# A change to a kernel

A Trainium2 kernel in Tile. Each change is traced through the code before it is run; then its result is given, and at the end why.

## The kernel

This version passes the check below. Parts that the changes do not touch are left out, as marked.

~~~python
from contextlib import ExitStack
import concourse.bass as bass
import concourse.tile as tile
from concourse import mybir
from concourse.bass import ts
from concourse.masks import make_identity
from concourse._compat import with_exitstack
FP = mybir.dt.float32
I32 = mybir.dt.int32
AF = mybir.ActivationFunctionType
ALU = mybir.AluOpType
AX = mybir.AxisListType
PSUM = bass.MemoryType.PSUM
P = 128
EPS = 1e-5
L2_EPS = 1e-12
HEADS = 16
SCALE = 16.0
ROOT_SCALE = 4.0
FAR = -3.0e38
@with_exitstack
def tile_adaln_attention_moe(
# ... lines 23 to 36 left out
):
    nc = tc.nc
    B, N, D = x.shape
    DC = D // P
    T = B * N
    NT = T // P
    TPB = N // P
    HID = wq.shape[1]
    DH = HID // HEADS
    QB = 512
    QT = QB // P
    NBLK = T // QB
    NJ = N // P
    PAIR = 2
    E = router.shape[1]
    I2 = w1.shape[2]
    I = I2 // 2
    FC = E * I // P
    IR = I - P
    TOP = 2
    SETS = ((0, (NBLK - 1) * QT), ((NBLK - 1) * QT, NT))
    def tiles_for(n):
        return (TOP * n * P + E * (P - 1)) // P
    NM = [tiles_for(t1 - t0) for t0, t1 in SETS]
    MOST = max(t1 - t0 for t0, t1 in SETS)
    xt = x.rearrange("b (t p) d -> p (b t) d", p=P)
    ot = out.rearrange("b (t p) d -> p (b t) d", p=P)
    const = ctx.enter_context(tc.tile_pool(name="const", bufs=1))
    keep = ctx.enter_context(tc.tile_pool(name="keep", bufs=1))
    xs = keep.tile([P, NT, D], FP, name="xs")
    hT = keep.tile([P, NT, DC, P], FP, name="hT")
    rows = hT.rearrange("p t c q -> p t (c q)")
    chosen = keep.tile([P, NT, TOP, E], FP, name="chosen")
    share = keep.tile([P, NT, TOP], FP, name="share")
    place = keep.tile([P, NT, TOP], FP, name="place")
    place_i = keep.tile([P, NT, TOP], I32, name="place_i")
    at_w1 = [keep.tile([P, n], I32, name=f"at_w1_{i}") for i, n in enumerate(NM)]
    at_w2 = [keep.tile([P, n], I32, name=f"at_w2_{i}") for i, n in enumerate(NM)]
    wkv_sb = const.tile([P, DC, 2 * DH], FP, name="wkv_sb")
    wq_sb = const.tile([P, DC, HID], FP, tag="wq", name="wq_sb")
    wout_sb = const.tile([P, HEADS, D], FP, name="wout_sb")
    rt_sb = const.tile([P, DC, E], FP, name="rt_sb")
    cT_sb = const.tile([P, DC, B], FP, name="cT_sb")
    gn_col = const.tile([P, DC], FP, name="gn_col")
    wmod_sb = keep.tile([P, DC, 6 * D], FP, tag="w1", name="wmod_sb")
    wmod_in = wmod.rearrange("(c p) n -> p c n", p=P)
    wq_in = wq.rearrange("(c p) n -> p c n", p=P)
    nc.sync.dma_start(out=cT_sb, in_=cT.rearrange("(c p) b -> p c b", p=P))
    for t in range(PAIR):
        nc.sync.dma_start(out=xs[:, t, :], in_=xt[:, t, :])
    nc.sync.dma_start(out=wmod_sb[:, :, : 2 * D], in_=wmod_in[:, :, : 2 * D])
    for t in range(PAIR, QT):
        nc.sync.dma_start(out=xs[:, t, :], in_=xt[:, t, :])
    nc.sync.dma_start(out=gn_col, in_=g_norm.rearrange("(c p) -> p c", p=P))
    nc.sync.dma_start(out=wkv_sb, in_=wkv.rearrange("(c p) n -> p c n", p=P))
    nc.sync.dma_start(out=wq_sb[:, :, :QB], in_=wq_in[:, :, :QB])
    for t in range(QT, TPB):
        nc.sync.dma_start(out=xs[:, t, :], in_=xt[:, t, :])
    nc.sync.dma_start(out=wq_sb[:, :, QB:], in_=wq_in[:, :, QB:])
    nc.sync.dma_start(out=wmod_sb[:, :, 2 * D :], in_=wmod_in[:, :, 2 * D :])
    nc.sync.dma_start(out=xs[:, TPB:, :], in_=xt[:, TPB:, :])
    nc.sync.dma_start(out=wout_sb, in_=wout.rearrange("(h p) n -> p h n", p=P))
    nc.sync.dma_start(out=rt_sb, in_=router.rearrange("(c p) e -> p c e", p=P))
    ident = const.tile([P, P], FP, name="ident")
    make_identity(nc, ident)
    ones = const.tile([P, P], FP, name="ones")
    nc.vector.memset(ones, 1.0)
    before = const.tile([P, P], FP, name="before")
    nc.gpsimd.affine_select(
        before, ones, [[1, P]], ALU.is_gt, 0.0, base=0, channel_multiplier=-1
    )
    counts = const.tile([P, NM[0]], FP, name="counts")
    for m in range(NM[0]):
        nc.vector.memset(counts[:, m : m + 1], float(m))
    minus_half = const.tile([P, QT], FP, name="minus_half")
    nc.vector.memset(minus_half, -0.5)
    rank = const.tile([P, E], FP, name="rank")
    for e in range(E):
        nc.vector.memset(rank[:, e : e + 1], float(E - e))
    one_ca = const.tile([P, B, D], FP, name="one_ca")
    sa = const.tile([P, B, D], FP, name="sa")
    gg = const.tile([P, B, D], FP, name="gg")
    gb = const.tile([P, B, D], FP, name="gb")
    one_cb = const.tile([P, D], FP, name="one_cb")
    sb = const.tile([P, D], FP, name="sb")
    def rsqrt(out, src, scale, add):
        nc.gpsimd.tensor_scalar(out, src, scale, add, ALU.mult, ALU.add)
        nc.gpsimd.tensor_tensor(out, out, minus_half[:, : out.shape[1]], ALU.pow)
    def statistics(pool, rows, n, name):
        mv = pool.tile([P, QT, 2], FP, tag="mv", name=f"mv_{name}")[:, :n, :]
        for i, row in enumerate(rows):
            st = pool.tile([P, 6], FP, tag="st", name=f"st_{name}_{i}")
            nc.vector.bn_stats(st, row)
            nc.vector.bn_aggr(mv[:, i, :], st)
        rs = pool.tile([P, QT], FP, tag="rs", name=f"rs_{name}")[:, :n]
        rsqrt(rs, mv[:, :, 1], 1.0, EPS)
        return mv, rs
    dram = ctx.enter_context(tc.tile_pool(name="dram", bufs=1, space=bass.MemoryType.DRAM))
    sorted_x = [dram.tile([n * P, D], FP, name=f"sorted_x{i}") for i, n in enumerate(NM)]
    sorted_y = [dram.tile([n * P, D], FP, name=f"sorted_y{i}") for i, n in enumerate(NM)]
    mx = ctx.enter_context(tc.tile_pool(name="mx", bufs=4))
    with ExitStack() as attn:
        big = attn.enter_context(tc.tile_pool(name="big", bufs=1))
        work = attn.enter_context(tc.tile_pool(name="work", bufs=2))
        small = attn.enter_context(tc.tile_pool(name="small", bufs=4))
        ps_s = attn.enter_context(tc.tile_pool(name="ps_s", bufs=3, space=PSUM))
        ps_o = attn.enter_context(tc.tile_pool(name="ps_o", bufs=2, space=PSUM))
        ps_m = attn.enter_context(tc.tile_pool(name="ps_m", bufs=3, space=PSUM))
        gout_bc = work.tile([P, QT, D], FP, tag="proj", name="gout_bc", bufs=1)[:, 0, :]
        nc.sync.dma_start(out=gout_bc, in_=g_out.partition_broadcast(P))
        sc = small.tile([P, DC, B], FP, tag="sc", name="sc", bufs=1)
        nc.scalar.activation(sc, cT_sb, AF.Silu)
        scb = work.tile([P, DC, B, P], FP, tag="scb", name="scb", bufs=1)
        nc.vector.tensor_copy(scb, sc.unsqueeze(3).to_broadcast([P, DC, B, P]))
        def mod_row(b, lo, n, name):
            ps = ps_m.tile([P, 2 * D], FP, tag="mm", name=f"{name}_{b}")
            for c in range(DC):
                nc.tensor.matmul(
                    ps[:, :n],
                    scb[:, c, b, :],
                    wmod_sb[:, c, lo : lo + n],
                    start=(c == 0),
                    stop=(c == DC - 1),
                )
            return ps
        def modulate_in(b):
            ps = mod_row(b, 0, 2 * D, "s_c")
            nc.vector.tensor_scalar(one_ca[:, b, :], ps[:, D:], 1.0, None, ALU.add)
            nc.scalar.copy(sa[:, b, :], ps[:, :D])
        def gate(dst, b, lo, name):
            ps = mod_row(b, lo, D, name)
            g = work.tile([P, D], FP, tag="h", name=f"g_{name}{b}")
            nc.vector.tensor_copy(g, ps[:, :D])
            mag = work.tile([P, D], FP, tag="z", name=f"mag_{name}{b}")
            nc.vector.scalar_tensor_tensor(mag, g, -1.0, g, ALU.mult, ALU.max)
            nc.vector.tensor_scalar(mag, mag, 0.25, None, ALU.max)
            nc.vector.tensor_scalar(g, g, 0.0, 2.0, ALU.is_ge, ALU.mult)
            nc.vector.scalar_tensor_tensor(dst, g, -1.0, mag, ALU.add, ALU.mult)
        def gate_a(b):
            gate(gg[:, b, :], b, 2 * D, "ga")
            nc.vector.tensor_tensor(gg[:, b, :], gg[:, b, :], gout_bc, ALU.mult)
        def gate_b(b):
            gate(gb[:, b, :], b, 5 * D, "gb")
        def modulate_moe(b):
            ps = mod_row(b, 3 * D, 2 * D, "s_b")
            nc.vector.tensor_scalar(one_cb, ps[:, D:], 1.0, None, ALU.add)
            nc.scalar.copy(sb, ps[:, :D])
        def clear_sorted():
            zero = work.tile([P, D], FP, tag="h", name="zero")
            nc.vector.memset(zero, 0.0)
            for n, to in zip(NM, sorted_x):
                nc.sync.dma_start(
                    out=to.rearrange("(m p) d -> p m d", p=P),
                    in_=zero.unsqueeze(1).to_broadcast([P, n, D]),
                )
        w1_at = []
        def load_w1():
            w1_sb = keep.tile([P, E, DC, I2], FP, tag="w1", name="w1_sb")
            w1_in = w1.rearrange("(c p) e i -> p e c i", p=P)
            for c in range(DC):
                nc.sync.dma_start(out=w1_sb[:, :, c, :], in_=w1_in[:, :, c, :])
            w1_at.append(w1_sb)
        def load_w2():
            w2s = const.tile([P, E, 2, D], FP, tag="wq", name="w2s")
            w2_in = w2.rearrange("(e i) n -> i e n", i=I)
            nc.gpsimd.memset(w2s[:, :, 1, :], 0.0)
            nc.sync.dma_start(out=w2s[:, :, 0, :], in_=w2_in[:P])
            nc.sync.dma_start(out=w2s[:IR, :, 1, :], in_=w2_in[P:])
            w1_at.append(w2s)
        kT = big.tile([P, T], FP, name="kT")
        vs = big.tile([P, NT, DH], FP, name="vs")
        def normalised(src, n, scale, name):
            sq = work.tile([P, n, DH], FP, tag="sq", name=f"sq_{name}", bufs=1)
            rn = small.tile([P, n], FP, tag="rn", name=f"rn_{name}")
            nc.scalar.activation(sq, src, AF.Square)
            nc.vector.tensor_reduce(rn, sq, AX.X, ALU.add)
            rsqrt(rn, rn, 1.0 / ROOT_SCALE**2, L2_EPS / (scale * ROOT_SCALE) ** 2)
            vn = work.tile([P, n, DH], FP, tag=f"vn{n}", name=f"vn_{name}")
            nc.vector.tensor_tensor(
                vn, src, rn.unsqueeze(2).to_broadcast([P, n, DH]), ALU.mult
            )
            return vn
        z_of, kn_of = {}, {}
        def norm_in(t, h, mv, rs, i):
            b = t // TPB
            nc.vector.scalar_tensor_tensor(
                h, xs[:, t, :], mv[:, i, 0:1], one_ca[:, b, :], ALU.subtract, ALU.mult
            )
            nc.vector.scalar_tensor_tensor(
                h, h, rs[:, i : i + 1], sa[:, b, :], ALU.mult, ALU.add
            )
        def norm_again(t, h, mv, rs, i):
            z = work.tile([P, D], FP, tag="z", name=f"z_{t}")
            nc.vector.tensor_scalar(
                z, h, mv[:, i, 0:1], rs[:, i : i + 1], ALU.subtract, ALU.mult
            )
            z_of[t] = z
        def key_value(t, pool, tag):
            z = z_of.pop(t)
            tp = ps_m.tile([P, DC, P], FP, tag="mm", name=f"tp_{t}")
# ... lines 237 to 242 left out
            kv = pool.tile([P, 2, DH], FP, tag=tag, name=f"kv_{t}")
# ... lines 244 to 253 left out
        def normalised_keys(tiles, kvs):
            rn = small.tile([P, QT], FP, tag="rn", name=f"rnk_{tiles[0]}")[:, : len(tiles)]
            for i, kv in enumerate(kvs):
                sq = work.tile([P, HG, DH], FP, tag="sq", name=f"sqk_{tiles[i]}", bufs=1)
                nc.scalar.activation(sq[:, 0, :], kv[:, 0, :], AF.Square, accum_out=rn[:, i : i + 1])
            rsqrt(rn, rn, 1.0 / ROOT_SCALE**2, L2_EPS / ROOT_SCALE**2)
            for i, kv in enumerate(kvs):
                kn = work.tile([P, DH], FP, tag="vn1", name=f"vnk_{tiles[i]}")
                nc.vector.tensor_scalar(kn, kv[:, 0, :], rn[:, i : i + 1], None, ALU.mult)
                kn_of[tiles[i]] = kn
        def prep_norm(t):
            mv, rs = statistics(small, [xs[:, t, :]], 1, f"p{t}")
            h = work.tile([P, D], FP, tag="h", name=f"h_{t}")
            norm_in(t, h, mv, rs, 0)
            mv, rs = statistics(small, [h], 1, f"n{t}")
            norm_again(t, h, mv, rs, 0)
        def prep_kv(t):
            normalised_keys([t], [key_value(t, ps_m, "mm")])
        def prep_key(t):
            kp = ps_m.tile([P, P], FP, tag="mm", name=f"kp_{t}")
            nc.tensor.transpose(kp, kn_of.pop(t), ident)
            nc.scalar.copy(kT[:, ts(t, P)], kp)
        HG = QB // DH
        NG = HEADS // HG
        CW = P // HG
        class Queries:
            def __init__(self, blk):
                self.blk = blk
                self.groups = []
                self.units = [(g, i) for g in range(NG) for i in range(QT)]
                self.made = []
            def make(self, pool=ps_m, tag="mm"):
                g, i = self.units.pop(0)
                q = pool.tile([P, HG, DH], FP, tag=tag, name=f"q_{self.blk}_{i}_{g}")
# ... lines 288 to 296 left out
            def turn(self, only_act=False):
                g, i, qn = self.made.pop(0)
                tp = ps_m.tile([P, HG, P], FP, tag="mm", name=f"qp_{self.blk}_{i}_{g}")
                for j in range(HG):
                    nc.tensor.transpose(tp[:, j, :], qn[:, j, :], ident)
                if i == 0:
                    self.groups.append(
                        big.tile([P, HG, QB], FP, tag="qT", name=f"qT_{self.blk}_{g}", bufs=NG + 1)
                    )
                dst = self.groups[g][:, :, ts(i, P)]
                if i % 2 and not only_act:
                    nc.vector.tensor_copy(dst, tp)
                else:
                    nc.scalar.copy(dst, tp)
            def head(self, h):
                return self.groups[h // HG][:, h % HG, :]
        def attention(blk, q, steps, besides):
# ... lines 314 to 316 left out
            def score(h, j):
                s = ps_s.tile([P, QB], FP, tag="s", name=f"s_{blk}_{h}_{j}")
                nc.tensor.matmul(
                    s, kT[:, ts(b * NJ + j, P)], q.head(h), start=True, stop=True
                )
                p = work.tile([P, QB], FP, tag="p", name=f"p_{blk}_{h}_{j}", bufs=4)
                nc.scalar.activation(p, s, AF.Exp)
                probs[h, j] = p
            def gather(h, j):
                p = probs.pop((h, j))
                if j == 0:
                    outs[h] = ps_o.tile([P, QB], FP, tag="o", name=f"o_{blk}_{h}")
                    sums[h] = work.tile(
                        [P, QB], FP, tag="sum", name=f"sum_{blk}_{h}", bufs=HG + 1
                    )
                    probs[h] = p
                nc.tensor.matmul(
                    outs[h], vs[:, b * NJ + j, :], p, start=(j == 0), stop=(j == NJ - 1)
                )
                if j:
                    first = probs.pop(h) if j == 1 else sums[h]
                    nc.vector.tensor_tensor(sums[h], first, p, ALU.add)
                if j == NJ - 1:
                    nc.scalar.copy(q.head(h), outs.pop(h))
            def close(h0):
                den = ps_m.tile([P, QB], FP, tag="mm", name=f"den_{blk}_{h0}")
# ... lines 343 to 350 left out
                rden = work.tile([P, QB], FP, tag="rden", name=f"rden_{blk}_{h0}", bufs=1)
                nc.vector.reciprocal(rden, den)
                spread = dram.tile([HG, QB], FP, tag="rden", name=f"spread_{blk}_{h0}", bufs=2)
                nc.sync.dma_start(out=spread, in_=rden[::CW, :])
                for i in range(HG):
                    wide = work.tile(
# ... lines 357 to 362 left out
            AHEAD = 2
# ... lines 364 to 375 left out
        def project(blk, q, last):
            o = work.tile([P, QT, D], FP, tag="proj", name=f"proj_{blk}", bufs=1)
            def heads(ps, i, lo, hi):
                for h in range(lo, hi):
                    nc.tensor.matmul(
                        ps,
                        q.head(h)[:, ts(i, P)],
                        wout_sb[:, h, :],
                        start=(h == 0),
                        stop=(h == HEADS - 1),
                    )
            first = HEADS - HG
            ps = [ps_m.tile([P, D], FP, tag="mm", name=f"pr_{blk}_{i}") for i in range(2)]
            heads(ps[0], 0, 0, 3)
            last()
            heads(ps[0], 0, 3, first)
            heads(ps[1], 1, 0, first)
            for i in range(2):
                heads(ps[i], i, first, HEADS)
                nc.scalar.copy(o[:, i, :], ps[i])
            for i in range(2, QT):
                ps = ps_m.tile([P, D], FP, tag="mm", name=f"pr_{blk}_{i}")
                heads(ps, i, 0, HEADS)
                nc.scalar.copy(o[:, i, :], ps)
            return o
        class Settle:
            def __init__(self, blk, o):
                self.blk, self.o = blk, o
                self.ls = keep.tile([P, QT, E], FP, tag="ls", name=f"ls_{blk}")
                self.pools(work, small, ps_m, "mm")
            def pools(self, wide, small, psum, tag):
                self.wide, self.small, self.psum, self.tag = wide, small, psum, tag
            def residual(self):
                blk, o = self.blk, self.o
                b = blk * QB // N
                t0 = blk * QT
                mv, rs = statistics(small, [o[:, i, :] for i in range(QT)], QT, f"o{blk}")
                for i in range(QT):
                    nc.vector.tensor_scalar(
                        o[:, i, :], o[:, i, :], mv[:, i, 0:1], rs[:, i : i + 1],
                        ALU.subtract, ALU.mult,
                    )
                    nc.vector.tensor_tensor(o[:, i, :], o[:, i, :], gg[:, b, :], ALU.mult)
                at = xs[:, t0 : t0 + QT, :]
                nc.vector.tensor_tensor(at, at, o, ALU.add)
            def norms(self):
                blk = self.blk
                self.mv, self.rs = statistics(
                    self.small, [xs[:, blk * QT + i, :] for i in range(QT)], QT, f"x{blk}"
                )
            def logits(self, i):
                t = self.blk * QT + i
                row = rows[:, t, :]
                nc.vector.scalar_tensor_tensor(
                    row, xs[:, t, :], self.mv[:, i, 0:1], one_cb, ALU.subtract, ALU.mult
                )
                nc.vector.scalar_tensor_tensor(
                    row, row, self.rs[:, i : i + 1], sb, ALU.mult, ALU.add
                )
                tp = self.psum.tile([P, DC, P], FP, tag=self.tag, name=f"tp2_{t}")
                for c in range(DC):
                    nc.tensor.transpose(tp[:, c, :], row[:, ts(c, P)], ident)
                rT = self.wide.tile([P, DC, P], FP, tag="h", name=f"rT_{t}")
                nc.scalar.copy(rT, tp)
                lg = self.psum.tile([P, E], FP, tag=self.tag, name=f"lg_{t}")
                for c in range(DC):
                    nc.tensor.matmul(
                        lg, rT[:, c, :], rt_sb[:, c, :], start=(c == 0), stop=(c == DC - 1)
                    )
                nc.vector.tensor_copy(self.ls[:, i, :], lg)
            def weights(self):
                blk, ls = self.blk, self.ls
                t0 = blk * QT
                def wide(a):
                    return a.unsqueeze(2).to_broadcast([P, QT, E])
                def largest(k):
                    m = self.small.tile([P, QT], FP, tag="m", name=f"m_{blk}_{k}")
                    at = chosen[:, t0 : t0 + QT, k, :]
                    nc.vector.tensor_reduce(m, ls, AX.X, ALU.max)
                    nc.vector.tensor_tensor(at, ls, wide(m), ALU.is_equal)
                    nc.vector.tensor_tensor(
                        at, at, rank.unsqueeze(1).to_broadcast([P, QT, E]), ALU.mult
                    )
                    r = self.small.tile([P, QT], FP, tag="r", name=f"r_{blk}_{k}")
                    nc.vector.tensor_reduce(r, at, AX.X, ALU.max)
                    nc.vector.tensor_tensor(at, at, wide(r), ALU.is_equal)
                    return m, at
                m1, at1 = largest(0)
                nc.vector.scalar_tensor_tensor(ls, at1, FAR, ls, ALU.mult, ALU.add)
                m2, at2 = largest(1)
                p1, e2 = share[:, t0 : t0 + QT, 0], share[:, t0 : t0 + QT, 1]
                nc.vector.tensor_tensor(e2, m2, m1, ALU.subtract)
                nc.scalar.activation(e2, e2, AF.Exp)
                nc.vector.tensor_scalar(p1, e2, 1.0, None, ALU.add)
                nc.vector.reciprocal(p1, p1)
                nc.vector.tensor_tensor(e2, e2, p1, ALU.mult)
        filled = [keep.tile([P, E], FP, name=f"filled_{i}") for i in range(len(SETS))]
        for f in filled:
            nc.vector.memset(f, 0.0)
        end = keep.tile([P, E], FP, name="end")
        filled_in = filled
        def count(blk, filled, work, psum, tag):
            t0 = blk * QT
            n = QT * TOP
            pairs = chosen[:, t0 : t0 + QT].rearrange("p t k e -> p (t k) e")
            ps = psum.tile([P, 2, n, E], FP, tag=tag, name=f"count_{blk}")
            for i, m in enumerate((before, ones)):
                nc.tensor.matmul(
                    ps[:, i].rearrange("p n e -> p (n e)"),
                    m,
                    pairs.rearrange("p n e -> p (n e)"),
                    start=True,
                    stop=True,
                )
            own = work.tile([P, n, E], FP, tag="z", name=f"own_{blk}")
            for i in range(n):
                nc.vector.tensor_tensor(own[:, i], ps[:, 0, i], filled, ALU.add)
                nc.vector.tensor_tensor(filled, filled, ps[:, 1, i], ALU.add)
            nc.vector.tensor_tensor(own, own, pairs, ALU.mult)
            nc.vector.tensor_reduce(
                place[:, t0 : t0 + QT].rearrange("p t k -> p (t k)"), own, AX.X, ALU.add
            )
        def bases(i, work):
            t0, t1 = SETS[i]
            filled = filled_in[i]
            over = work.tile([P, E, MOST], FP, tag="z", name=f"over_{i}")
            nc.vector.tensor_scalar(
                over, counts[:, :MOST].unsqueeze(1).to_broadcast([P, E, MOST]), float(P), None, ALU.mult
            )
            nc.vector.tensor_tensor(
                over, filled.unsqueeze(2).to_broadcast([P, E, MOST]), over, ALU.is_gt
            )
            nc.vector.tensor_reduce(filled, over, AX.X, ALU.add)
            nc.vector.tensor_copy(end[:, 0:1], filled[:, 0:1])
            for e in range(1, E):
                nc.vector.tensor_tensor(
                    end[:, e : e + 1], end[:, e - 1 : e], filled[:, e : e + 1], ALU.add
                )
            nc.vector.tensor_tensor(filled, end, filled, ALU.subtract)
            nc.vector.tensor_scalar(filled, filled, float(P), None, ALU.mult)
            n = (t1 - t0) * TOP
            base = work.tile([P, n, E], FP, tag="h", name=f"base_{i}")
            nc.vector.tensor_tensor(
                base,
                chosen[:, t0:t1].rearrange("p t k e -> p (t k) e"),
                filled.unsqueeze(1).to_broadcast([P, n, E]),
                ALU.mult,
            )
            first = work.tile([P, n], FP, tag="z", name=f"first_{i}")
            nc.vector.tensor_reduce(first, base, AX.X, ALU.add)
            nc.vector.tensor_tensor(
                place_i[:, t0:t1].rearrange("p t k -> p (t k)"),
                place[:, t0:t1].rearrange("p t k -> p (t k)"),
                first,
                ALU.add,
            )
            n = NM[i]
            past = work.tile([P, n, E], FP, tag="h", name=f"past_{i}")
            nc.vector.tensor_tensor(
                past,
                counts[:, :n].unsqueeze(2).to_broadcast([P, n, E]),
                end.unsqueeze(1).to_broadcast([P, n, E]),
                ALU.is_ge,
            )
            owner = work.tile([P, n], FP, tag="z", name=f"owner_{i}")
            nc.vector.tensor_reduce(owner, past, AX.X, ALU.add)
            nc.vector.tensor_scalar(owner, owner, float(E - 1), None, ALU.min)
            nc.vector.tensor_scalar(at_w1[i], owner, float(DC * I2), None, ALU.mult)
            nc.vector.tensor_scalar(at_w2[i], owner, float(2 * D), None, ALU.mult)
        def scatter(to, n, i, t):
            nc.gpsimd.indirect_dma_start(
                out=sorted_x[i],
                out_offset=bass.IndirectOffsetOnAxis(ap=to[:, n : n + 1], axis=0),
                in_=rows[:, t, :],
                in_offset=None,
            )
        def scatter_some(n0, n):
            to = work.tile([P, HG, DH], I32, tag="sq", name=f"to_{n0}", bufs=1)[:, 0, :n]
            nc.vector.tensor_copy(to, place_i.rearrange("p t k -> p (t k)")[:, n0 : n0 + n])
            for i in range(n):
                scatter(to, i, 0, (n0 + i) // TOP)
        def warm(n, name):
            ps = ps_m.tile([P, QB], FP, tag="mm", name=f"warm_{name}")
            for _ in range(n):
                nc.tensor.matmul(
                    ps.rearrange("p (a b) -> p a b", b=P),
                    ones,
                    ones.unsqueeze(1).to_broadcast([P, QB // P, P]),
                    start=True,
                    stop=True,
                )
        q = Queries(0)
        pairs = [list(range(t, t + PAIR)) for t in range(0, QT, PAIR)]
        first = [statistics(small, [xs[:, t, :] for t in ts2], PAIR, f"p{ts2[0]}") for ts2 in pairs]
        warm(3, "a")
        modulate_in(0)
        warm(5, "b")
        second, hs = [], {}
        for ts2, (mv, rs) in zip(pairs, first):
            both = work.tile([P, QB], FP, tag="p", name=f"h_{ts2[0]}", bufs=4)
            for i, t in enumerate(ts2):
                hs[t] = both[:, ts(i, D)]
                norm_in(t, hs[t], mv, rs, i)
            second.append(statistics(small, [hs[t] for t in ts2], PAIR, f"n{ts2[0]}"))
        for n, (ts2, (mv, rs)) in enumerate(zip(pairs, second)):
# ... lines 581 to 592 left out
        HALF = NJ // 2
        settle = None
        for blk in range(NBLK):
# ... lines 596 to 601 left out
            def at(h, j, f, *a):
                besides[h * NJ + j].append(lambda: f(*a))
# ... lines 604 to 609 left out
            if settle is not None:
                for i in range(QT):
                    at(1 + i, 2, settle.logits, i)
                at(1 + QT, 2, settle.weights)
                at(1 + QT, 4, count, blk - 1, filled[0], work, ps_m, "mm")
            if blk == 0:
                for i, t in enumerate(range(QT, TPB)):
                    at(0, i, prep_norm, t)
                    at(0, i + 1, prep_kv, t)
# ... lines 619 to 629 left out
            if blk == NBLK - 1:
                at(QT + 2, 2, bases, 0, work)
                for n in range(TOP * SETS[0][1] // 3):
                    at(QT + 3 + n, 3, scatter_some, 3 * n, 3)
                at(HEADS - HG + 1, 0, load_w2)
            for t in range(TPB, NT):
                h = 8 + t - TPB
                if blk == 0:
                    at(h, 1, prep_norm, t)
                    at(h, 3, prep_kv, t)
                    at(h, 6, prep_key, t)
            last = attention(blk, q, steps, besides)
            settle = Settle(blk, project(blk, q, last))
            settle.residual()
            if after is not None:
                settle.norms()
            q = after
        w1_sb, w2s = w1_at
    with ExitStack() as moe:
        mg = moe.enter_context(tc.tile_pool(name="mg", bufs=3))
        ms = moe.enter_context(tc.tile_pool(name="ms", bufs=2))
        my = moe.enter_context(tc.tile_pool(name="my", bufs=4))
        ps_u = moe.enter_context(tc.tile_pool(name="ps_u", bufs=3, space=PSUM))
        ps_t = moe.enter_context(tc.tile_pool(name="ps_t", bufs=3, space=PSUM))
        ps_y = moe.enter_context(tc.tile_pool(name="ps_y", bufs=2, space=PSUM))
        TURNS = 3
        acts = [mg.tile([P, 2 * P], FP, name=f"sact_{i}", bufs=1) for i in range(TURNS)]
        for a in acts:
            nc.gpsimd.memset(a[:, I:], 0.0)
        w1_flat = w1_sb.rearrange("p e c i -> p (e c i)")
        w2_flat = w2s.rearrange("p e c d -> p (e c d)")
        last = (E - 1) * DC * I2
        class Sorted:
            def __init__(self, i, m):
                self.i, self.at = i, m
                self.m = m + sum(NM[:i])
                self.x = mx.tile([P, D], FP, tag="x", name=f"x_{self.m}")
                nc.sync.dma_start(out=self.x, in_=sorted_x[i][ts(m, P), :])
            def turn(self):
                m = self.m
                tp = ps_t.tile([P, DC, P], FP, tag="t", name=f"xp_{m}")
                for c in range(DC):
                    nc.tensor.transpose(tp[:, c, :], self.x[:, ts(c, P)], ident)
                self.xT = mg.tile([P, DC, P], FP, tag="xT", name=f"xT_{m}")
                if m % 2:
                    nc.vector.tensor_copy(self.xT, tp)
                else:
                    nc.scalar.copy(self.xT, tp)
            def up(self):
                m = self.m
                at = nc.values_load(
                    at_w1[self.i][0:1, self.at : self.at + 1],
                    engines=[mybir.EngineType.PE],
                    min_val=0,
                    max_val=last,
                    skip_runtime_bounds_check_because="the expert's number is clamped",
                )
                u = ps_u.tile([P, I2], FP, tag="u", name=f"su_{m}")
                for c in range(DC):
                    nc.tensor.matmul(
                        u,
                        self.xT[:, c, :],
                        w1_flat[:, c * I2 :][:, bass.ds(at, I2)],
                        start=(c == 0),
                        stop=(c == DC - 1),
                    )
                g = mg.tile([P, I], FP, tag="g", name=f"sg_{m}")
                nc.scalar.activation(g, u[:, :I], AF.Silu)
                self.act = acts[m % TURNS]
                nc.vector.tensor_tensor(self.act[:, :I], g, u[:, I:], ALU.mult)
            def turn_back(self):
                m = self.m
                tp = ps_t.tile([P, 2, P], FP, tag="t", name=f"ap_{m}")
                for c in range(2):
                    nc.tensor.transpose(tp[:, c, :], self.act[:, ts(c, P)], ident)
                self.actT = mg.tile([P, 2, P], FP, tag="sactT", name=f"sactT_{m}")
                if m % 2:
                    nc.scalar.copy(self.actT, tp)
                else:
                    nc.vector.tensor_copy(self.actT, tp)
            def down(self):
                m = self.m
                at = nc.values_load(
                    at_w2[self.i][0:1, self.at : self.at + 1],
                    engines=[mybir.EngineType.PE],
                    min_val=0,
                    max_val=(E - 1) * 2 * D,
                    skip_runtime_bounds_check_because="the expert's number is clamped",
                )
                y = ps_y.tile([P, D], FP, tag="y", name=f"sy_{m}")
                for c in range(2):
                    nc.tensor.matmul(
                        y,
                        self.actT[:, c, :],
                        w2_flat[:, c * D :][:, bass.ds(at, D)],
                        start=(c == 0),
                        stop=(c == 1),
                    )
                ysb = mg.tile([P, D], FP, tag="ysb", name=f"ysb_{m}")
                if m % 2:
                    nc.scalar.copy(ysb, y)
                else:
                    nc.vector.tensor_copy(ysb, y)
                nc.sync.dma_start(out=sorted_y[self.i][ts(self.at, P), :], in_=ysb)
        def gather(t):
            i = 0 if t < SETS[0][1] else 1
            ys = []
            for k in range(TOP):
                y = my.tile([P, D], FP, tag=f"y{k}", name=f"y{k}_{t}")
                nc.gpsimd.indirect_dma_start(
                    out=y,
                    out_offset=None,
                    in_=sorted_y[i],
                    in_offset=bass.IndirectOffsetOnAxis(ap=place_i[:, t, k : k + 1], axis=0),
                )
                ys.append(y)
            return ys
        def combine(t, ys):
            nc.scalar.activation(ys[0], ys[0], AF.Copy, scale=share[:, t, 0:1])
            nc.vector.scalar_tensor_tensor(
                ys[0], ys[1], share[:, t, 1:2], ys[0], ALU.mult, ALU.add
            )
            res = my.tile([P, D], FP, tag="res", name=f"res_{t}", bufs=2)
            nc.vector.tensor_tensor(res, ys[0], gb[:, t // TPB, :], ALU.mult)
            nc.vector.tensor_tensor(res, res, xs[:, t, :], ALU.add)
            nc.sync.dma_start(out=ot[:, t, :], in_=res)
        settle.pools(mg, ms, ps_t, "t")
        tiles = [None] * sum(NM)
        gathered = []
        LAG = 4
        for m in range(sum(NM) + LAG):
            if m < NM[0]:
                tiles[m] = Sorted(0, m)
            elif m < len(tiles):
                tiles[m] = Sorted(1, m - NM[0])
            if m < len(tiles):
                tiles[m].turn()
            if 0 <= m - 1 < len(tiles):
                tiles[m - 1].up()
            if 0 <= m - 3 < len(tiles):
                tiles[m - 3].turn_back()
            if 0 <= m - LAG < len(tiles):
                tiles[m - LAG].down()
            if m == 1:
                settle.norms()
            elif 2 <= m < 2 + QT:
                settle.logits(m - 2)
            elif m == 2 + QT:
                settle.weights()
            elif m == 3 + QT:
                count(NBLK - 1, filled[1], mg, ps_t, "t")
            elif m == 4 + QT:
                bases(1, mg)
            elif m == 5 + QT:
                for t in range(*SETS[1]):
                    for k in range(TOP):
                        scatter(place_i[:, t], k, 1, t)
            t = m - NM[0] - LAG
            if 0 <= t < SETS[0][1]:
                gathered.append((t, gather(t)))
            if t >= 2 and gathered:
                combine(*gathered.pop(0))
        while gathered:
            combine(*gathered.pop(0))
        for t in range(*SETS[1]):
            gathered.append((t, gather(t)))
        while gathered:
            combine(*gathered.pop(0))
_OUT = ((2, 1024, 256), "float32")
def kernel(**inputs):
    import numpy as np
    import concourse.bacc as bacc
    from concourse.bass_utils import run_bass_kernel_spmd
    w2 = np.asarray(inputs["L0_ffn_w2"])
    laid = [
        ("x", inputs["L0_attn_x"]),
        ("g_norm", inputs["L0_attn_g_norm"]),
        ("wq", inputs["L0_attn_Wq"]),
        ("wkv", inputs["L0_attn_Wkv"]),
        ("wout", inputs["L0_attn_Wout"]),
        ("g_out", inputs["L0_attn_g_out"]),
        ("router", np.asarray(inputs["L0_ffn_router_w"]).T),
        ("w1", np.asarray(inputs["L0_ffn_w1"]).transpose(2, 0, 1)),
        ("w2", w2.transpose(0, 2, 1).reshape(-1, w2.shape[1])),
        ("cT", np.asarray(inputs["L0_c"]).T),
        ("wmod", inputs["L0_wmod"]),
    ]
    nc = bacc.Bacc("TRN2", target_bir_lowering=False, num_devices=1)
    arrays, args = {}, []
    for name, a in laid:
        a = np.ascontiguousarray(a)
        arrays[f"in_{name}_dram"] = a
        args.append(
            nc.dram_tensor(
                f"in_{name}_dram", a.shape, mybir.dt.from_np(a.dtype), kind="ExternalInput"
            ).ap()
        )
    shape, dtype = _OUT
    args.append(
        nc.dram_tensor(
            "out_dram", shape, mybir.dt.from_np(np.dtype(dtype)), kind="ExternalOutput"
        ).ap()
    )
    with tile.TileContext(nc) as tc:
        tile_adaln_attention_moe(tc, *args)
    r = run_bass_kernel_spmd(nc, [arrays], core_ids=[0])
    return r.results[0]["out_dram"]
~~~

## The check

Each version is built for the chip and then run in the instruction-level simulator with its race detector on. The run must end, and the outputs must be finite and agree with the reference within bounds. A version can fail by a data race, a semaphore race, a deadlock, NaN or inf, wrong values, a read of memory that it has not written, or a refusal by the build. The simulator fills memory that was never written with NaN and refuses most reads of bytes that still belong to an earlier tile. Tile gives a tile its slot at its first write; tiles of one tag take their slots in the order in which the code first writes them, while other ready work may be reordered; a deadlock over slots is found when the kernel is built.

## Change 1, to the kernel above

~~~diff
--- before.py
+++ after.py
@@ -64,12 +64,14 @@
     const = ctx.enter_context(tc.tile_pool(name="const", bufs=1))
     keep = ctx.enter_context(tc.tile_pool(name="keep", bufs=1))
     xs = keep.tile([P, NT, D], FP, name="xs")
-    hT = keep.tile([P, NT, DC, P], FP, name="hT")
-    rows = hT.rearrange("p t c q -> p t (c q)")
+    WEIGHT, TO, BATCH, ROW = D, D + 1, D + 2, D + 4
+    rows = keep.tile([P, NT, ROW], FP, name="rows")
+    hT = rows[:, :, :D].rearrange("p t (c q) -> p t c q", q=P)
     chosen = keep.tile([P, NT, TOP, E], FP, name="chosen")
-    share = keep.tile([P, NT, TOP], FP, name="share")
+    share = keep.tile([P, NT], FP, name="share")
     place = keep.tile([P, NT, TOP], FP, name="place")
     place_i = keep.tile([P, NT, TOP], I32, name="place_i")
+    second_to = keep.tile([P, NT], I32, name="second_to")
     at_w1 = [keep.tile([P, n], I32, name=f"at_w1_{i}") for i, n in enumerate(NM)]
     at_w2 = [keep.tile([P, n], I32, name=f"at_w2_{i}") for i, n in enumerate(NM)]
     wkv_sb = const.tile([P, DC, 2 * DH], FP, name="wkv_sb")
@@ -110,6 +112,20 @@
         nc.vector.memset(counts[:, m : m + 1], float(m))
     minus_half = const.tile([P, QT], FP, name="minus_half")
     nc.vector.memset(minus_half, -0.5)
+    for i, (t0, t1) in enumerate(SETS):
+        first_to = rows[:, t0:t1, TO].bitcast(I32)
+        nc.gpsimd.iota(
+            second_to[:, t0:t1], [[TOP * P, t1 - t0]], base=0, channel_multiplier=TOP
+        )
+        nc.vector.tensor_copy(first_to, second_to[:, t0:t1])
+        nc.vector.tensor_scalar(second_to[:, t0:t1], second_to[:, t0:t1], 1, None, ALU.add)
+    for b in range(B):
+        nc.vector.memset(rows[:, b * TPB : (b + 1) * TPB, BATCH:], float(b))
+    empty_to = const.tile([P, len(SETS)], I32, name="empty_to")
+    for i, (t0, t1) in enumerate(SETS):
+        nc.gpsimd.iota(
+            empty_to[:, i : i + 1], [[0, 1]], base=TOP * (t1 - t0) * P, channel_multiplier=1
+        )
     rank = const.tile([P, E], FP, name="rank")
     for e in range(E):
         nc.vector.memset(rank[:, e : e + 1], float(E - e))
@@ -132,9 +148,13 @@
         rsqrt(rs, mv[:, :, 1], 1.0, EPS)
         return mv, rs
     dram = ctx.enter_context(tc.tile_pool(name="dram", bufs=1, space=bass.MemoryType.DRAM))
-    sorted_x = [dram.tile([n * P, D], FP, name=f"sorted_x{i}") for i, n in enumerate(NM)]
-    sorted_y = [dram.tile([n * P, D], FP, name=f"sorted_y{i}") for i, n in enumerate(NM)]
-    mx = ctx.enter_context(tc.tile_pool(name="mx", bufs=4))
+    sorted_x = [dram.tile([n * P, ROW], FP, name=f"sorted_x{i}") for i, n in enumerate(NM)]
+    results = [
+        dram.tile([(TOP * (t1 - t0) + 1) * P, D], FP, name=f"results{i}")
+        for i, (t0, t1) in enumerate(SETS)
+    ]
+    EARLY = 3
+    mx = ctx.enter_context(tc.tile_pool(name="mx", bufs=1))
     with ExitStack() as attn:
         big = attn.enter_context(tc.tile_pool(name="big", bufs=1))
         work = attn.enter_context(tc.tile_pool(name="work", bufs=2))
@@ -182,12 +202,13 @@
             nc.vector.tensor_scalar(one_cb, ps[:, D:], 1.0, None, ALU.add)
             nc.scalar.copy(sb, ps[:, :D])
         def clear_sorted():
-            zero = work.tile([P, D], FP, tag="h", name="zero")
-            nc.vector.memset(zero, 0.0)
-            for n, to in zip(NM, sorted_x):
+            for i, (n, to) in enumerate(zip(NM, sorted_x)):
+                zero = work.tile([P, ROW], FP, tag="h", name=f"zero_{i}")
+                nc.vector.memset(zero, 0.0)
+                nc.vector.tensor_copy(zero[:, TO : TO + 1].bitcast(I32), empty_to[:, i : i + 1])
                 nc.sync.dma_start(
                     out=to.rearrange("(m p) d -> p m d", p=P),
-                    in_=zero.unsqueeze(1).to_broadcast([P, n, D]),
+                    in_=zero.unsqueeze(1).to_broadcast([P, n, ROW]),
                 )
         w1_at = []
         def load_w1():
@@ -405,19 +426,23 @@
                 self.pools(work, small, ps_m, "mm")
             def pools(self, wide, small, psum, tag):
                 self.wide, self.small, self.psum, self.tag = wide, small, psum, tag
-            def residual(self):
+            def of_outputs(self):
+                o = self.o
+                self.mv, self.rs = statistics(
+                    small, [o[:, i, :] for i in range(QT)], QT, f"o{self.blk}"
+                )
+            def residual(self, i0, i1):
                 blk, o = self.blk, self.o
                 b = blk * QB // N
                 t0 = blk * QT
-                mv, rs = statistics(small, [o[:, i, :] for i in range(QT)], QT, f"o{blk}")
-                for i in range(QT):
+                for i in range(i0, i1):
                     nc.vector.tensor_scalar(
-                        o[:, i, :], o[:, i, :], mv[:, i, 0:1], rs[:, i : i + 1],
+                        o[:, i, :], o[:, i, :], self.mv[:, i, 0:1], self.rs[:, i : i + 1],
                         ALU.subtract, ALU.mult,
                     )
                     nc.vector.tensor_tensor(o[:, i, :], o[:, i, :], gg[:, b, :], ALU.mult)
-                at = xs[:, t0 : t0 + QT, :]
-                nc.vector.tensor_tensor(at, at, o, ALU.add)
+                at = xs[:, t0 + i0 : t0 + i1, :]
+                nc.vector.tensor_tensor(at, at, o[:, i0:i1, :], ALU.add)
             def norms(self):
                 blk = self.blk
                 self.mv, self.rs = statistics(
@@ -425,7 +450,7 @@
                 )
             def logits(self, i):
                 t = self.blk * QT + i
-                row = rows[:, t, :]
+                row = rows[:, t, :D]
                 nc.vector.scalar_tensor_tensor(
                     row, xs[:, t, :], self.mv[:, i, 0:1], one_cb, ALU.subtract, ALU.mult
                 )
@@ -463,7 +488,7 @@
                 m1, at1 = largest(0)
                 nc.vector.scalar_tensor_tensor(ls, at1, FAR, ls, ALU.mult, ALU.add)
                 m2, at2 = largest(1)
-                p1, e2 = share[:, t0 : t0 + QT, 0], share[:, t0 : t0 + QT, 1]
+                p1, e2 = rows[:, t0 : t0 + QT, WEIGHT], share[:, t0 : t0 + QT]
                 nc.vector.tensor_tensor(e2, m2, m1, ALU.subtract)
                 nc.scalar.activation(e2, e2, AF.Exp)
                 nc.vector.tensor_scalar(p1, e2, 1.0, None, ALU.add)
@@ -542,18 +567,21 @@
             nc.vector.tensor_scalar(owner, owner, float(E - 1), None, ALU.min)
             nc.vector.tensor_scalar(at_w1[i], owner, float(DC * I2), None, ALU.mult)
             nc.vector.tensor_scalar(at_w2[i], owner, float(2 * D), None, ALU.mult)
-        def scatter(to, n, i, t):
+        def scatter(to, i, t):
             nc.gpsimd.indirect_dma_start(
                 out=sorted_x[i],
-                out_offset=bass.IndirectOffsetOnAxis(ap=to[:, n : n + 1], axis=0),
+                out_offset=bass.IndirectOffsetOnAxis(ap=to, axis=0),
                 in_=rows[:, t, :],
                 in_offset=None,
             )
-        def scatter_some(n0, n):
-            to = work.tile([P, HG, DH], I32, tag="sq", name=f"to_{n0}", bufs=1)[:, 0, :n]
-            nc.vector.tensor_copy(to, place_i.rearrange("p t k -> p (t k)")[:, n0 : n0 + n])
+        def scatter_some(k, t, n):
+            to = work.tile([P, HG, DH], I32, tag="sq", name=f"to_{k}_{t}", bufs=1)[:, 0, :n]
+            nc.vector.tensor_copy(to, place_i[:, t : t + n, k])
             for i in range(n):
-                scatter(to, i, 0, (n0 + i) // TOP)
+                scatter(to[:, i : i + 1], 0, t + i)
+        def choose_second(t0, t1):
+            nc.gpsimd.tensor_copy(rows[:, t0:t1, WEIGHT], share[:, t0:t1])
+            nc.gpsimd.tensor_copy(rows[:, t0:t1, TO].bitcast(I32), second_to[:, t0:t1])
         def warm(n, name):
             ps = ps_m.tile([P, QB], FP, tag="mm", name=f"warm_{name}")
             for _ in range(n):
@@ -629,8 +657,11 @@
                 at(9, 0, load_w1)
             if blk == NBLK - 1:
                 at(QT + 2, 2, bases, 0, work)
-                for n in range(TOP * SETS[0][1] // 3):
-                    at(QT + 3 + n, 3, scatter_some, 3 * n, 3)
+                times = [(k, t) for k in range(TOP) for t in range(0, SETS[0][1], 3)]
+                for n, (k, t) in enumerate(times):
+                    if k and not t:
+                        at(QT + 3 + n, 2, choose_second, *SETS[0])
+                    at(QT + 3 + n, 3, scatter_some, k, t, 3)
                 at(HEADS - HG + 1, 0, load_w2)
             for t in range(TPB, NT):
                 h = 8 + t - TPB
@@ -640,8 +671,9 @@
                     at(h, 6, prep_key, t)
             last = attention(blk, q, steps, besides)
             settle = Settle(blk, project(blk, q, last))
-            settle.residual()
+            settle.of_outputs()
             if after is not None:
+                settle.residual(0, QT)
                 settle.norms()
             q = after
         w1_sb, w2s = w1_at
@@ -659,11 +691,19 @@
         w1_flat = w1_sb.rearrange("p e c i -> p (e c i)")
         w2_flat = w2s.rearrange("p e c d -> p (e c d)")
         last = (E - 1) * DC * I2
+        RING = 12
+        PRE = 7
+        FETCH = sum(NM) - 1 - PRE
+        def row_buffer(name):
+            return mg.tile([P, TOP * D], FP, tag="x", name=name, bufs=RING)
         class Sorted:
             def __init__(self, i, m):
                 self.i, self.at = i, m
                 self.m = m + sum(NM[:i])
-                self.x = mx.tile([P, D], FP, tag="x", name=f"x_{self.m}")
+                if self.m < EARLY:
+                    self.x = mx.tile([P, ROW], FP, name=f"x_{self.m}")
+                else:
+                    self.x = row_buffer(f"x_{self.m}")[:, :ROW]
                 nc.sync.dma_start(out=self.x, in_=sorted_x[i][ts(m, P), :])
             def turn(self):
                 m = self.m
@@ -671,10 +711,7 @@
                 for c in range(DC):
                     nc.tensor.transpose(tp[:, c, :], self.x[:, ts(c, P)], ident)
                 self.xT = mg.tile([P, DC, P], FP, tag="xT", name=f"xT_{m}")
-                if m % 2:
-                    nc.vector.tensor_copy(self.xT, tp)
-                else:
-                    nc.scalar.copy(self.xT, tp)
+                nc.scalar.copy(self.xT, tp)
             def up(self):
                 m = self.m
                 at = nc.values_load(
@@ -703,10 +740,7 @@
                 for c in range(2):
                     nc.tensor.transpose(tp[:, c, :], self.act[:, ts(c, P)], ident)
                 self.actT = mg.tile([P, 2, P], FP, tag="sactT", name=f"sactT_{m}")
-                if m % 2:
-                    nc.scalar.copy(self.actT, tp)
-                else:
-                    nc.vector.tensor_copy(self.actT, tp)
+                nc.scalar.copy(self.actT, tp)
             def down(self):
                 m = self.m
                 at = nc.values_load(
@@ -725,76 +759,90 @@
                         start=(c == 0),
                         stop=(c == 1),
                     )
-                ysb = mg.tile([P, D], FP, tag="ysb", name=f"ysb_{m}")
-                if m % 2:
-                    nc.scalar.copy(ysb, y)
-                else:
-                    nc.vector.tensor_copy(ysb, y)
-                nc.sync.dma_start(out=sorted_y[self.i][ts(self.at, P), :], in_=ysb)
-        def gather(t):
+                ysb = mg.tile([P, D], FP, tag="ysb", name=f"ysb_{m}", bufs=4)
+                nc.vector.scalar_tensor_tensor(
+                    ysb, y, self.x[:, WEIGHT : WEIGHT + 1], self.gate, ALU.mult, ALU.mult
+                )
+                nc.gpsimd.indirect_dma_start(
+                    out=results[self.i],
+                    out_offset=bass.IndirectOffsetOnAxis(
+                        ap=self.x[:, TO : TO + 1].bitcast(I32), axis=0
+                    ),
+                    in_=ysb,
+                    in_offset=None,
+                )
+            def gates(self):
+                if self.i:
+                    self.gate = gb[:, B - 1, :]
+                    return
+                self.gate = mg.tile([P, D], FP, tag="gate", name=f"gate_{self.m}")
+                nc.vector.scalar_tensor_tensor(
+                    self.gate, gb_more, self.x[:, BATCH : BATCH + 1], gb[:, 0, :],
+                    ALU.mult, ALU.add,
+                )
+        def fetch(t):
             i = 0 if t < SETS[0][1] else 1
-            ys = []
-            for k in range(TOP):
-                y = my.tile([P, D], FP, tag=f"y{k}", name=f"y{k}_{t}")
-                nc.gpsimd.indirect_dma_start(
-                    out=y,
-                    out_offset=None,
-                    in_=sorted_y[i],
-                    in_offset=bass.IndirectOffsetOnAxis(ap=place_i[:, t, k : k + 1], axis=0),
-                )
-                ys.append(y)
-            return ys
-        def combine(t, ys):
-            nc.scalar.activation(ys[0], ys[0], AF.Copy, scale=share[:, t, 0:1])
-            nc.vector.scalar_tensor_tensor(
-                ys[0], ys[1], share[:, t, 1:2], ys[0], ALU.mult, ALU.add
-            )
-            res = my.tile([P, D], FP, tag="res", name=f"res_{t}", bufs=2)
-            nc.vector.tensor_tensor(res, ys[0], gb[:, t // TPB, :], ALU.mult)
+            at = t - SETS[i][0]
+            y = row_buffer(f"y_{t}").rearrange("p (k d) -> p k d", k=TOP)
+            nc.sync.dma_start(
+                out=y,
+                in_=results[i][TOP * at * P : TOP * (at + 1) * P, :].rearrange(
+                    "(p k) d -> p k d", k=TOP
+                ),
+            )
+            return y
+        def combine(t, y):
+            res = my.tile([P, D], FP, tag="res", name=f"res_{t}")
+            nc.vector.tensor_tensor(res, y[:, 0, :], y[:, 1, :], ALU.add)
             nc.vector.tensor_tensor(res, res, xs[:, t, :], ALU.add)
             nc.sync.dma_start(out=ot[:, t, :], in_=res)
         settle.pools(mg, ms, ps_t, "t")
-        tiles = [None] * sum(NM)
-        gathered = []
+        gb_more = mg.tile([P, D], FP, name="gb_more", bufs=1)
+        nc.vector.tensor_tensor(gb_more, gb[:, 1, :], gb[:, 0, :], ALU.subtract)
+        which = [(i, m) for i, n in enumerate(NM) for m in range(n)]
+        tiles = []
+        fetched = []
         LAG = 4
-        for m in range(sum(NM) + LAG):
-            if m < NM[0]:
-                tiles[m] = Sorted(0, m)
-            elif m < len(tiles):
-                tiles[m] = Sorted(1, m - NM[0])
+        for m in range(len(which) + LAG):
+            while len(tiles) < min(m + 1 + PRE, len(which)):
+                tiles.append(Sorted(*which[len(tiles)]))
             if m < len(tiles):
                 tiles[m].turn()
             if 0 <= m - 1 < len(tiles):
                 tiles[m - 1].up()
             if 0 <= m - 3 < len(tiles):
+                tiles[m - 3].gates()
                 tiles[m - 3].turn_back()
             if 0 <= m - LAG < len(tiles):
                 tiles[m - LAG].down()
-            if m == 1:
+            if m < QT:
+                settle.residual(m, m + 1)
+            elif m == QT:
                 settle.norms()
-            elif 2 <= m < 2 + QT:
-                settle.logits(m - 2)
-            elif m == 2 + QT:
+            elif QT < m <= 2 * QT:
+                settle.logits(m - QT - 1)
+            elif m == 2 * QT + 1:
                 settle.weights()
-            elif m == 3 + QT:
+            elif m == 2 * QT + 2:
                 count(NBLK - 1, filled[1], mg, ps_t, "t")
-            elif m == 4 + QT:
+            elif m == 2 * QT + 3:
                 bases(1, mg)
-            elif m == 5 + QT:
-                for t in range(*SETS[1]):
-                    for k in range(TOP):
-                        scatter(place_i[:, t], k, 1, t)
-            t = m - NM[0] - LAG
+                for k in range(TOP):
+                    if k:
+                        choose_second(*SETS[1])
+                    for t in range(*SETS[1]):
+                        scatter(place_i[:, t, k : k + 1], 1, t)
+            t = m - FETCH
             if 0 <= t < SETS[0][1]:
-                gathered.append((t, gather(t)))
-            if t >= 2 and gathered:
-                combine(*gathered.pop(0))
-        while gathered:
-            combine(*gathered.pop(0))
+                fetched.append((t, fetch(t)))
+            if t >= 2 and fetched:
+                combine(*fetched.pop(0))
+        while fetched:
+            combine(*fetched.pop(0))
         for t in range(*SETS[1]):
-            gathered.append((t, gather(t)))
-        while gathered:
-            combine(*gathered.pop(0))
+            fetched.append((t, fetch(t)))
+        while fetched:
+            combine(*fetched.pop(0))
 _OUT = ((2, 1024, 256), "float32")
 def kernel(**inputs):
     import numpy as np
~~~

### Trace

1. The hunks, in order.
- `rows` becomes `[P, NT, 260]`; `hT` is a view of columns 0..255; `share` loses a dim; new `second_to`.
- Set-up: iotas into `second_to` and `empty_to`, writes to `rows` columns `TO` and `BATCH:`.
- DRAM: `sorted_x` 260 wide; `results` replaces `sorted_y`; `mx` gets `bufs=1`.
- `clear_sorted`: one `zero` per set (tag "h"), with a dummy destination.
- `residual` is split into `of_outputs` and `residual(i0, i1)`.
- `logits` and `weights`: views into `rows`; `p1` goes to column `WEIGHT`.
- `scatter`, `scatter_some`, new `choose_second`, and their schedule.
- The last block's `residual` leaves the `attn` stack.
- MoE: ring tag "x" (`bufs=12`), three `mx` tiles, copies on ScalarE, `gates`, scatter to `results`, `fetch`, a new loop.

2. Numbers. B=2, N=1024, D=256, NT=16, TPB=8, QT=4, NBLK=4, `SETS=((0,12),(12,16))`. `wout` laid `(h p) n` gives DH=128, HG=4. E is not printed; with E=8, NM=[31,15], sum 46, FETCH=38. `attention`, `close`, `key_value` and `make` are partly left out and are not relied on.

3. Are all 260 columns of `rows` written before a scatter reads `rows[:, t, :]`? Columns 0..255 come from `logits`, 256 from `weights` (`p1`), 257 from `tensor_copy(first_to, ...)`, 258..259 from the `BATCH:` memset. Set 0 blocks are settled by head `1 + QT` = 5 of block 3 and the scatters start at head 7. Set 1 has `weights` at m=9 and scatters at m=11. No column is unwritten.

4. Destinations. The iota gives 256·t + 2p for the local tile t; `second_to` adds 1. `fetch` reads rows 256·at..256·at+255 as `(p k)`, so row 2p+k lands at `y[p, k]`, which matches. Set 0 reaches at most 256·11+255 = 3071. Empty slots go to 3072+p, inside the 25·128 = 3200 rows. In one DMA, real rows are distinct and dummy rows differ by partition, which meets the Trainium skill, "DMA: Bandwidth & Descriptors", on unique scatter indices. Successive DMAs write the same `results` tile, which Tile tracks. Empty slots carry weight 0 and x = 0, and their rows are never fetched.

5. `choose_second`. `times` has 8 entries at heads 7..14. n=0..3 are k=0; n=4 is (1,0), where `choose_second` sits at head 11, j=2, after the last k=0 scatter (head 10, j=3) and before the first k=1 scatter (head 11, j=3). It overwrites columns that earlier indirect DMAs read, a write-after-read on the tile `rows` that Tile orders. Its operands are SBUF only, legal for GpSimd. For set 1 the `if k:` branch stands between the two t loops in the same way.

6. Gates. `gb_more·BATCH + gb[:,0]` yields `gb[:,0]` for tiles 0..7 and `gb[:,1]` up to rounding for tiles 8..11. Set 1 (tiles 12..15) uses `gb[:, 1]`. `gates` of tile j runs at m=j+3, `down` at m=j+4: two live of three slots. The `ysb` instruction has one PSUM input, `y`. The sum w1·y1·g + w2·y2·g + xs equals the old formula.

7. The `mx` tiles. Three tiles under `bufs=1` are live together. Their names differ, as with `sact_{i}` under `bufs=1`, which are live together across the whole loop; each has its own slot, 3·1040 bytes against 4096 before.

8. Does the ring of 12 run dry? At trip m the loop creates tile m+7, and tiles m−4..m+7 are live: 12. The slot needed was freed by `down(m−5)` one trip earlier. At m=38 tile 45 is created (34..45), `down(34)` frees one, `fetch(0)` takes it: 11+1. At m=39: 36..45 plus y0, y1 = 12. At m=40: 37..45 plus y0..y2 = 12, then `combine` frees y0. At m=49, t=11, the last set-0 fetch. The count never passes 12.

9. DRAM order. The first set-1 tile (index 31) is created at m=24, after the scatters of m=11. The last set-0 `down` (tile 30) is at m=34, before `fetch(0)` at m=38. Set-1 fetches follow the loop. Each read comes after its writers in the trace.

10. `self.mv` reuse. `residual(m, m+1)` runs at m=0..3 and `norms` replaces `mv`, `rs` at m=4; `logits` follow at m=5..8. The values are the right ones in each call.

11. Which pools own the operands of the deferred `residual`? `o = work.tile([P, QT, D], FP, tag="proj", ...)` in `project`, and `of_outputs` calls `statistics(small, ...)`, so `mv` and `rs` are tiles of `small`. Both pools were entered with `attn.enter_context`. For block 3, `after` is None, so only `of_outputs` runs inside `with ExitStack() as attn:`. The stack then closes `big`, `work` and `small`, and `mg`, `ms`, `my` open. At m=0, `settle.residual(0, 1)` issues `tensor_scalar(o[:, 0, :], o[:, 0, :], self.mv[:, 0, 0:1], self.rs[:, 0:1], ...)`, which reads and writes tiles of two closed pools; m=1..3 repeat this. `settle.pools(mg, ms, ps_t, "t")` redirects only later allocations and moves neither `o` nor the statistics. In the earlier version `xs`, `ls`, `rows`, `w1_sb` and `w2s`, all carried over the boundary, lived in `keep` or `const`. No printed line keeps these three tiles alive, so the suspicion stands.

12. What follows from it? The instruction is traced while the kernel is built, after the pool context has ended, so a builder check on released tiles is the first thing it meets. The Trainium skill does not say how such a use is treated. If it were accepted, the outcome would turn on addresses: `big` held 8+8+5·8 = 56 KiB, and the MoE pools need about 52 KiB (ring 24, `ysb` 4, `res` 4, six tags near 3 each or less). New tiles might then miss `o` entirely, or cover it and make the read one of another tile's bytes.

13. Space. Attention phase: `rows` +256 bytes, tag "h" a few dozen bytes per slot, `mx` about −1 KiB, so it does not grow. The MoE phase fits in what `attn` gave back. PSUM pools are unchanged at 8 banks.

14. Weighing. Indices, ring depth, DRAM order and arithmetic all close. One fault is present on every schedule: the last block's `residual` uses `o`, `mv` and `rs` after their pools have closed. It arises at trace time, before any simulation, so a refusal by the build ranks first. A read of bytes owned by another tile ranks second, and a pass remains possible if the use is accepted and the addresses do not overlap. The forecast is a refusal by the build.

Verdict before the run: the build refuses it (chance of passing: 24 in 100).

### Result

The version passed the check. It also gave the right result on a Trainium2 chip.

## Why change 1 passed

A near version read memory that it had not written, or went out of bounds:

~~~text
RuntimeError: Attempt to read data for sbuf tensor rows_62 (id: 7) accessed memory that's partially uninitialized
~~~

From that version to this one:

~~~diff
--- before.py
+++ after.py
@@ -121,5 +121,5 @@
         nc.vector.tensor_scalar(second_to[:, t0:t1], second_to[:, t0:t1], 1, None, ALU.add)
     for b in range(B):
-        nc.vector.memset(rows[:, b * TPB : (b + 1) * TPB, BATCH], float(b))
+        nc.vector.memset(rows[:, b * TPB : (b + 1) * TPB, BATCH:], float(b))
     empty_to = const.tile([P, len(SETS)], I32, name="empty_to")
     for i, (t0, t1) in enumerate(SETS):
~~~

Two places could have broken.

First, `scatter` reads `rows[:, t, :]`, all `ROW` = 260 columns. `logits` writes 0..255, `weights` 256 (`WEIGHT`), the copy into `first_to` 257 (`TO`), and the memset of `BATCH:` writes 258..259. The near version's memset covers `BATCH` alone, so column 259 has no writer. Its message, `rows_62` "partially uninitialized", likely comes from that indirect DMA, the only printed read spanning the whole row. The rule comes from the message: in a read that the simulator checks, such as this DMA's, every byte in the read pattern must have been written, even padding that no arithmetic uses. The near version on a chip: not run.

Second, the last block's `residual(m, m + 1)` uses `o`, `self.mv` and `self.rs` after `attn` has closed `work` and `small`. Tile schedules when the `TileContext` exits, and a tile's release depends on all its accessors, so the late accesses still count. That rule belongs to Tile; the build accepted the use, and the simulator and the chip gave the right result. `residual` reads only `o`, the statistics, `gg` and `xs`, none of them from an MoE pool, so no operand makes it wait on a tile that might want its bytes. Whether the MoE tiles waited for those releases or lay at other addresses, no run shows.

The trace in hindsight. Steps 11, 12 and 14 went wrong. Step 11 ended on "No printed line keeps these three tiles alive", assuming that leaving `with ExitStack() as attn:` frees a tile at that point. Step 12 supposed "a builder check on released tiles". Step 14 then called it "One fault is present on every schedule", a verdict resting on unknown builder behaviour. Step 12's fallback, that an accepted use "would turn on addresses", rests on the same assumption as step 11: with a release that depends on all accessors, an overlap in addresses alone does not make the late read one of another tile's bytes. The second-ranked fault, a read of another tile's bytes, is not in the passing version either.

The printed code places both stacks inside one `with tile.TileContext(nc) as tc:`, and lists the operands of `residual`, none from `mg`, `ms` or `my`. With releases that depend on all accessors, this closes the suspicion.

Step 3 closed the risk that the near version shows. The recount of steps 2 and 8 holds under the assumed E=8: NM=[31,15], FETCH=38, a peak of 12 ring slots.

To carry over. When a change widens a row with side columns and a DMA moves the whole row, list a writer for every column, padding included. When a use of a tile moves past the end of its pool's `with` block inside one `TileContext`, check whether that use depends on tiles that could need its bytes, rather than presuming a refusal.
